# A change to a kernel

A Trainium2 kernel in raw Bass. Each change is traced through the code before it is run; then its result is given, and at the end why.

## The inputs

The reference program's inputs, by name, type and shape:

~~~text
x: float32 [4, 256, 256]
ctx_2048: float32 [4, 512, 256]
mask_Bx1xSxS2_ff0: float32 [4, 1, 256, 512]
mask_BxS2_bf1: bool [4, 512]
mask_BxS2_ik0: int32 [4, 512]
L0_xattn_ln1_scale: float32 [256]
L0_xattn_ln1_offset: float32 [256]
L0_xattn_wq1: float32 [256, 2048]
L0_xattn_bq1: float32 [2048]
L0_xattn_wk1: float32 [256, 2048]
L0_xattn_bk1: float32 [2048]
L0_xattn_wv1: float32 [256, 2048]
L0_xattn_bv1: float32 [2048]
L0_xattn_wo1: float32 [2048, 256]
L0_xattn_bo1: float32 [256]
L0_xattn_bias_k1: float32 [1, 1, 16, 128]
L0_xattn_bias_v1: float32 [1, 1, 16, 128]
L0_xattn_ln2_scale: float32 [256]
L0_xattn_ln2_offset: float32 [256]
L0_xattn_wq2: float32 [256, 2048]
L0_xattn_bq2: float32 [2048]
L0_xattn_wk2: float32 [256, 2048]
L0_xattn_bk2: float32 [2048]
L0_xattn_wv2: float32 [256, 2048]
L0_xattn_bv2: float32 [2048]
L0_xattn_wo2: float32 [2048, 256]
L0_xattn_bo2: float32 [256]
L0_xattn_bias_k2: float32 [1, 1, 16, 128]
L0_xattn_bias_v2: float32 [1, 1, 16, 128]
L0_xattn_ln_mlp_scale: float32 [256]
L0_xattn_ln_mlp_offset: float32 [256]
L0_xattn_w_fc1: float32 [256, 1024]
L0_xattn_b_fc1: float32 [1024]
L0_xattn_w_fc2: float32 [1024, 256]
L0_xattn_b_fc2: float32 [256]
L1_xattn_Wq: float32 [256, 256]
L1_xattn_bq: float32 [256]
L1_xattn_Wk: float32 [256, 64]
L1_xattn_bk: float32 [64]
L1_xattn_Wv: float32 [256, 64]
L1_xattn_bv: float32 [64]
L1_xattn_Wo: float32 [256, 256]
L1_xattn_bo: float32 [256]
L1_xattn_gamma: float32 [256]
L1_xattn_beta: float32 [256]
L2_xattn_Wq: float32 [256, 256]
L2_xattn_Wk: float32 [256, 256]
L2_xattn_Wv: float32 [256, 256]
L2_xattn_Wo: float32 [256, 256]
L2_xattn_ln_gamma: float32 [256]
L2_xattn_ln_beta: float32 [256]
L2_xattn_gate: float32 [1]
L3_xattn_q_w: float32 [256, 256]
L3_xattn_q_b: float32 [256]
L3_xattn_kv_w: float32 [256, 512]
L3_xattn_kv_b: float32 [512]
L3_xattn_out_w: float32 [256, 256]
L3_xattn_out_b: float32 [256]
L3_xattn_postnorm_w: float32 [256]
L3_xattn_mlp_w1: float32 [256, 1024]
L3_xattn_mlp_b1: float32 [1024]
L3_xattn_mlp_w2: float32 [1024, 256]
L3_xattn_mlp_b2: float32 [256]
~~~

## The kernel

This version passes the check below. Parts that the changes do not touch are left out, as marked.

~~~python
import numpy as np
import concourse.bass as bass
from concourse import mybir
from contextlib import ExitStack
FP32 = mybir.dt.float32
FP32R = mybir.dt.float32r
INT32 = mybir.dt.int32
UINT8 = mybir.dt.uint8
ALU = mybir.AluOpType
ACT = mybir.ActivationFunctionType
AX = mybir.AxisListType
P = 128
B, Q, S, D = 4, 256, 512, 256
T = B * Q
C = B * S
XT = T // P
KD = D // P
QT = Q // P
ST = S // P
# ... lines 20 to 23 left out
PACK_COLS = 8
# ... lines 25 to 29 left out
def mm3(pe, out, lh, ll, rh, rl, start, stop):
    pe.matmul(out, lh, rh, start=start, stop=False)
    pe.matmul(out, lh, rl, start=False, stop=False)
    return pe.matmul(out, ll, rh, start=False, stop=stop)
# ... lines 34 to 45 left out
def semaphores(nc, ctx, prefix=""):
    taken = []
    def clear():
        nc.clear_and_free_semaphores(taken)
        nc.all_engine_barrier()
    def make(name):
        taken.append(nc.alloc_semaphore(prefix + name))
        return taken[-1]
    ctx.callback(clear)
    return make
class Shared:
    def __init__(self, nc, ctx):
        sb = lambda n, s, d=FP32: ctx.enter_context(nc.sbuf_tensor(n, s, d))
        self.ident = sb("ident", [P, P])
        self.xs = sb("xs", [P, XT, D])
        self.ctx_hi = sb("ctx_hi", [P, KD, C], FP32R)
        self.ctx_lo = sb("ctx_lo", [P, KD, C], FP32R)
        self.bank = [ctx.enter_context(nc.psum_tensor(f"bank{i}", [P, 2, 512], FP32)) for i in range(4)]
    def one(self, n):
        return self.bank[n // 2][:, n % 2, :]
# ... lines 66 to 68 left out
        sem = semaphores(nc, ctx)
# ... lines 70 to 73 left out
        block = ctx.enter_context(nc.Block())
        @block.sync
        def _(sp):
            for b in range(B):
                sp.dma_start(ctok[:, b * ST:(b + 1) * ST, :],
                             ctx_dram[b * S:(b + 1) * S, :].rearrange("(t p) d -> p t d", p=P)).then_inc(ctx_loaded[b], 16)
            sp.dma_start(sh.xs[:], x_dram.rearrange("(t p) d -> p t d", p=P)).then_inc(x_loaded, 16)
            sp.wait_ge(x_loaded, 16)
        @block.gpsimd
        def _(pool):
            pool.memset(sh.ident[:], 0.0).then_inc(ident_ready, 1)
            pool.wait_ge(ident_ready, 1)
            pool.affine_select(out=sh.ident[:], in_=sh.ident[:], compare_op=ALU.not_equal, fill=1.0, base=0,
                               pattern=[[-1, P]], channel_multiplier=1).then_inc(ident_ready, 1)
# ... lines 88 to 100 left out
        def _(act):
            for n in range(B * KD):
                b, k = n // KD, n % KD
                act.wait_ge(turned, n + 1)
                act.activation(sh.ctx_hi[:, k, b * S:(b + 1) * S], sh.one(n % 8), ACT.Copy).then_inc(high_ready, 1)
        @block.vector
        def _(dve):
            for n in range(B * KD):
                b, k = n // KD, n % KD
                dve.wait_ge(high_ready, n + 1)
                dve.tensor_tensor(sh.ctx_lo[:, k, b * S:(b + 1) * S], sh.one(n % 8),
                                  sh.ctx_hi[:, k, b * S:(b + 1) * S].bitcast(FP32), ALU.subtract).then_inc(low_ready, 1)
class Steps:
    def __init__(self, per, ahead=0):
        self.per, self.ahead = per, ahead
# ... lines 116 to 128 left out
def attention0(nc, sh, packs, ln_cols, u_init, wq_dram, lk_dram, bq_lk_dram, passes=2, pairs=NP0):
    NC, NM = len(CHUNKS0), len(MIXES0)
    n_chunk = {x: n for n, x in enumerate(CHUNKS0)}
# ... lines 132 to 141 left out
    with ExitStack() as ctx:
        sb = lambda n, s, d=FP32: ctx.enter_context(nc.sbuf_tensor(n, s, d))
        sem = semaphores(nc, ctx)
        raw = sb("raw", [P, PACK_W])
        w_hi, w_lo = sb("w_hi", [P, 8, D], FP32R), sb("w_lo", [P, 8, D], FP32R)
        cols = sb("cols", [P, PACK_COLS])
# ... lines 148 to 167 left out
        NPB = 4
        neg_max, total, learned_e, denom = (sb(n, [P, NPB]) for n in ("neg_max", "total", "learned_e", "denom"))
# ... lines 170 to 184 left out
        block = ctx.enter_context(nc.Block())
        s_bank = lambda g: sh.one(g % 3)
        t_bank = lambda g: sh.one(3 + g % 2)
# ... lines 188 to 357 left out
            def scores(it, g):
                b, hh, qt = g // 4, g // 2 % 2, g % 2
                if g % 2 == 0:
                    pe.wait_ge(chunk_ready, CH1.after(it, n_chunk[f"k{hh}", b]))
                pe.wait_ge(exp_ready, TILE1.after(it, tile_before(g)))
                mm3(pe, s_bank(g), q_hi[:, b % 2, hh, qt * P:(qt + 1) * P], q_lo[:, b % 2, hh, qt * P:(qt + 1) * P],
                    k_hi[:, b % 2, hh, :], k_lo[:, b % 2, hh, :], True, True).then_inc(scores_ready, 1)
            def turn(it, g):
                pe.wait_ge(probs_ready, TILE.after(it, g))
                pe.wait_ge(pt_ready, TILE1.after(it, g - 2))
                for s in range(ST):
                    last = pe.transpose(t_bank(g)[:, s * P:(s + 1) * P], probs[:, g % NPB, s * P:(s + 1) * P], sh.ident[:])
                last.then_inc(turned, 1)
# ... lines 371 to 653 left out
class Small:
    def __init__(self, name, heads, hd, kv_heads, keys, scale, mix_from, early_from, early_step):
        self.name, self.NH, self.HD, self.KVH, self.SK, self.scale = name, heads, hd, kv_heads, keys, scale
# ... lines 657 to 661 left out
        self.W = 2 * D + 2 * self.KF
        self.GT = 8 * self.UQ
        self.KT = keys // P
        self.parts = 1 if keys <= 512 else 2
        self.PW = keys // self.parts
# ... lines 667 to 669 left out
        VC = {32: 4, 16: 2}[heads]
# ... lines 671 to 681 left out
        last = 2 * self.UQ - 1
# ... lines 683 to 688 left out
        chunks = self.v_chunks + self.early
        self.n_chunk = {x: n for n, x in enumerate(chunks)}
# ... lines 691 to 694 left out
L2 = Small("l2", 16, 16, 16, 512, 0.25, 5, 7, 2)
L3 = Small("l3", 16, 16, 16, 768, 1.0 / 16, 4, 9, 3)
ROWS = 65
MASKED = 1e30
def small_attention(nc, sh, L, k_src, weights, cols_dram, rows_dram, mask_dram, gate_dram, dest):
    HD, UQ, GT, KH, SK, KT, PW = L.HD, L.UQ, L.GT, L.KH, L.SK, L.KT, L.PW
# ... lines 701 to 708 left out
    src_hi, src_lo = k_src
    with ExitStack() as ctx:
        sb = lambda n, s, d=FP32: ctx.enter_context(nc.sbuf_tensor(L.name + n, s, d))
        sem = semaphores(nc, ctx, L.name)
        w_raw = sb("w_raw", [P, KD, L.W])
        w_hi, w_lo = sb("w_hi", [P, KD, L.W], FP32R), sb("w_lo", [P, KD, L.W], FP32R)
        cols = sb("cols", [P, 4])
        rows = sb("rows", [P, L.KF + D])
        gate = sb("gate", [P, 1])
        x_b = sb("x_b", [P, QT, D])
        src = [sb(f"src_{n}", [P, KD, S + Q], FP32R) for n in ("hi", "lo")]
        q_full = sb("q_full", [P, KD, Q])
        q_part = [sb(f"q_{n}", [P, KD, Q], FP32R) for n in ("hi", "lo")]
        k_part = [sb(f"k_{n}", [P, L.KK, SK], FP32R) for n in ("hi", "lo")]
        q_stack = [sb(f"q_stack{i}", [ROWS, 4, Q], FP32R) for i in range(2)]
        k_stack = [sb(f"k_stack{i}", [ROWS, KH, SK], FP32R) for i in range(2)]
        values = sb("values", [P, KT, L.KVH, 32])
        pt = sb("pt", [P, 2, 4, KT, P])
# ... lines 727 to 729 left out
            mask_raw = sb("mask_raw", [B, S], mask_dram.dtype)
            mask_bias = sb("mask_bias", [B, S])
# ... lines 732 to 734 left out
        neg_max = sb("neg_max", [P, L.NPB])
        av_sb = sb("av_sb", [P, P])
        inv = sb("inv", [P, 4])
        attn, result = (w_raw[:, i, 0:QT * D].rearrange("p (t d) -> p t d", t=QT) for i in range(2))
        attn_hi, attn_lo = sb("attn_hi", [P, KD, Q], FP32R), sb("attn_lo", [P, KD, Q], FP32R)
        q_rows = nc.dram_tensor(L.name + "_q_rows", (B, 2, D, Q), FP32).ap()
        k_rows = nc.dram_tensor(L.name + "_k_rows", (B, 2, L.KF, SK), FP32).ap()
# ... lines 742 to 749 left out
        stack_loaded = (stack_loaded0, stack_loaded1)
        keys_stored = (keys_stored0, keys_stored1)
        pt_copied = (pt_copied_dve, pt_copied_act)
        NSM = 2 + (L is L2)
        STACKS_SET, SETUP = 6, 9
        block = ctx.enter_context(nc.Block())
# ... lines 756 to 900 left out
            def scores(it, g):
                qd, qt, h = g // 8, g // 4 % 2, g % 4
                if g % 8 == 0:
                    pe.wait_ge(stack_loaded[qd % 2], stack_count(it, qd))
                pe.wait_ge(max_ready, TILE.after(it, g - L.NSB))
                for c in range(L.parts):
                    last = pe.matmul(s_bank(g)[:, c, :], q_stack[qd % 2][:, h, qt * P:(qt + 1) * P],
                                     k_stack[qd % 2][:, h % KH, c * PW:(c + 1) * PW], start=True, stop=True)
                last.then_inc(scores_ready, 1)
            def turn(it, g):
                pe.wait_ge(exp_ready, TILE.after(it, g))
                for c in range(L.parts):
                    m = part_of(g, c)
                    pe.wait_ge(pt_copied[m % 2], PARTS.after(it, m // 2 - 1))
                    for s in range(TP):
                        last = pe.transpose(sh.one(4 + m % 2)[:, s * P:(s + 1) * P],
                                            probs[:, g % L.NPB, (c * TP + s) * P:(c * TP + s + 1) * P], sh.ident[:])
                    last.then_inc(turned, 1)
# ... lines 919 to 996 left out
            def exp(it, g):
                act.wait_ge(max_ready, TILE.after(it, g))
                to = probs[:, g % L.NPB, :].rearrange("p (c k) -> p c k", c=L.parts)
                at = neg_max[:, g % L.NPB:g % L.NPB + 1]
                act.activation(to, to, ACT.Exp, bias=at,
                               scale=-1.0).then_inc(exp_ready, 1)
# ... lines 1003 to 1058 left out
        def _(dve):
# ... lines 1060 to 1104 left out
            def mix(it, x):
                kind, j = x
                n = MIX.after(it, L.n_mix[x])
                if kind == "back":
                    dve.wait_ge(mix_done, n)
                    by_head = m_bank[:, 0:P].rearrange("p (h d) -> p h d", h=4)
                    dve.reciprocal(inv[:], by_head[:, :, HD]).then_inc(inv_ready, 1)
                    dve.wait_ge(inv_ready, it * halves + j + 1)
                    at = (j // 2) * 4 * HD
# ... lines 1114 to 1120 left out
                elif kind == "out":
# ... lines 1122 to 1127 left out
                    at = bass.ds(it * QT, QT)
# ... lines 1129 to 1153 left out
            for k in range(KD):
                for n in range(2):
                    dve.wait_ge(w_high, 2 * k + n + 1)
                    part = slice(n * (L.W // 2), (n + 1) * (L.W // 2))
                    dve.tensor_tensor(w_lo[:, k, part], w_raw[:, k, part], w_hi[:, k, part].bitcast(FP32), ALU.subtract)\
                       .then_inc(w_split, 1)
            dve.wait_ge(small_loaded, NSM * 16)
            if L is not L2:
                dve.memset(gate[:], 1.0).then_inc(gate_ready, 1)
            dve.wait_ge(gate_ready, 1)
            dve.tensor_scalar(cols[:, 0:2], cols[:, 0:2], L.scale, None, ALU.mult).then_inc(cols_ready, 1)
            for x in L.early:
                chunk(-1, x, start=True)
                if x[0] == "x" and key_mask:
                    dve.wait_ge(mask_loaded, 16)
                    dve.tensor_scalar(mask_bias[:], mask_raw[:], 0.0, -MASKED, ALU.is_equal, ALU.mult).then_inc(mask_row_steps, 1)
            dve.wait_ge(setup_done, SETUP)
            if not key_mask:
                next_mask(0)
            for g in range(L.max_ahead):
                tile_max(0, g)
            round_of(0, first=True)
            with dve.Fori(1, B - 1) as b:
                round_of(b)
# ... lines 1178 to 1183 stand in the diff
    for i, t in enumerate(tiles):
        dve.wait_ge(stats_done, i + 1)
        dve.bn_aggr(mv[:, t, :], stats[:, t, :]).then_inc(mv_ready, 1)
def norm_stream_and_context(nc, sh, rows_dram, ctx_dram, cols_dram, out_hi, out_lo):
    CT = C // P
    with ExitStack() as ctx:
        sb = lambda n, s, d=FP32: ctx.enter_context(nc.sbuf_tensor("n2" + n, s, d))
        sem = semaphores(nc, ctx, "n2")
        rows = sb("rows", [P, 2 * D])
        x_stats, x_mv = sb("x_stats", [P, XT, 6]), sb("x_mv", [P, XT, 2])
        x_var, x_root, x_rstd, x_newton = (sb("x_" + n, [P, XT]) for n in ("var", "root", "rstd", "newton"))
        (rows_loaded, x_stats_done, x_mv_ready, x_var_ready, x_root_ready, x_rstd_steps, x_normed, x_scaled_pool,
         x_scaled_dve) = map(sem, ("rows_loaded x_stats_done x_mv_ready x_var_ready x_root_ready x_rstd_steps x_normed "
                                   "x_scaled_pool x_scaled_dve").split())
        ctok = sb("ctok", [P, CT, D])
        cols = sb("cols", [P, 2, KD])
# ... lines 1200 to 1202 left out
        cols_loaded, stats_done, mv_ready, var_ready, root_ready, rstd_steps, normed, turned, scaled, high, split = map(
            sem, "cols_loaded stats_done mv_ready var_ready root_ready rstd_steps normed turned scaled high split".split())
        ctx_loaded = [sem(f"ctx_loaded{b}") for b in range(B)]
        block = ctx.enter_context(nc.Block())
        @block.sync
        def _(sp):
            sp.dma_start(rows[:], rows_dram.partition_broadcast(P)).then_inc(rows_loaded, 16)
            for b in range(B):
                sp.dma_start(ctok[:, b * ST:(b + 1) * ST, :],
                             ctx_dram[b * S:(b + 1) * S, :].rearrange("(t p) d -> p t d", p=P)).then_inc(ctx_loaded[b], 16)
            sp.dma_start(cols[:], cols_dram).then_inc(cols_loaded, 16)
        @block.tensor
        def _(pe):
            for n in range(B * KD):
                b, k = n // KD, n % KD
                pe.wait_ge(normed, (b + 1) * ST)
                for t in range(ST):
                    last = pe.transpose(sh.one(n)[:, t * P:(t + 1) * P],
                                        ctok[:, b * ST + t, k * P:(k + 1) * P], sh.ident[:])
                last.then_inc(turned, 1)
        @block.scalar
        def _(act):
            act.wait_ge(x_var_ready, 1)
            act.activation(x_root[:], x_var[:], ACT.Sqrt).then_inc(x_root_ready, 1)
            for b in range(B):
                at = slice(b * ST, (b + 1) * ST)
# ... lines 1229 to 1231 left out
            for n in range(B * KD):
# ... lines 1233 to 1236 left out
                act.activation(full[:, n % 2, :], sh.one(n), ACT.Identity, scale=cols[:, 0, k:k + 1],
                               bias=cols[:, 1, k:k + 1]).then_inc(scaled, 1)
        @block.gpsimd
        def _(pool):
# ... lines 1241 to 1252 left out
        def _(dve):
# ... lines 1254 to 1290 left out
FT = FF // P
def mlp(nc, sh, name, tokens, gelu, rms, eps, w1_dram, w2_dram, cols_dram, b2_dram, out_dram=None):
    HT = T // 2
    with ExitStack() as ctx:
        sb = lambda n, s, d=FP32: ctx.enter_context(nc.sbuf_tensor(name + n, s, d))
        sem = semaphores(nc, ctx, name)
        w1_raw, w2_raw = sb("w1_raw", [P, KD, FF]), sb("w2_raw", [P, FT, D])
        w1 = [sb(f"w1_{n}", [P, KD, FF], FP32R) for n in ("hi", "lo")]
        w2 = [sb(f"w2_{n}", [P, FT, D], FP32R) for n in ("hi", "lo")]
        cols = sb("cols", [P, FT + 2 * KD])
# ... lines 1301 to 1305 left out
        h = [sb(f"h_{n}", [P, KD, T], FP32R) for n in ("hi", "lo")]
        a_full = sb("a_full", [P, 2, HT])
        a = [sb(f"a_{n}", [P, FT, HT], FP32R) for n in ("hi", "lo")]
# ... lines 1309 to 1312 left out
        block = ctx.enter_context(nc.Block())
# ... lines 1314 to 1327 left out
        parts = [[w1[j][:, i // 2, i % 2 * 512:(i % 2 + 1) * 512] for i in range(4)] +
                 [w2[j][:, 2 * i:2 * i + 2, :] for i in range(4)] for j in range(2)]
        @block.gpsimd
        def _(pool):
            for i in range(8):
                pool.wait_ge(w_high, i + 1)
                pool.tensor_tensor(parts[1][i], raw[i], parts[0][i].bitcast(FP32), ALU.subtract).then_inc(w_split, 1)
# ... lines 1335 to 1395 left out
        def _(dve):
# ... lines 1397 to 1415 left out
            for n in range(4):
                half, k = n // 2, n % 2
                to = [h[j][:, k, half * HT:(half + 1) * HT] for j in range(2)]
# ... lines 1419 to 1425 left out
            for half in range(2):
# ... lines 1427 to 1435 left out
                for t in range(4):
# ... lines 1437 to 1439 left out
                    dve.tensor_tensor(sh.xs[:, n, :], sh.one(n % 4)[:, 0:D], sh.xs[:, n, :], ALU.add).then_inc(added, 1)
def layer0_packs(get):
    packs = np.zeros((2 * NP0 + 1, P, PACK_W), np.float32)
    for a in range(2):
        w = {n: get(f"w{n}{a + 1}") for n in "qkvo"}
        small = [get(f"bq{a + 1}"), get(f"bk{a + 1}"), get(f"bias_v{a + 1}").reshape(-1), get(f"bv{a + 1}")]
        for hp in range(NP0):
            to, heads = packs[a * NP0 + hp], slice(hp * 2 * HD0, (hp + 1) * 2 * HD0)
# ... lines 1448 to 1455 left out
def layer0_consts(get):
# ... lines 1457 to 1461 left out
    lk = np.stack([get(f"bias_k{a}").reshape(-1) for a in (1, 2)])
    bq_lk = np.stack([np.stack([get(f"bq{a}").reshape(H0, HD0), get(f"bias_k{a}").reshape(H0, HD0)], 1) for a in (1, 2)])
    return np.ascontiguousarray(ln), u, wq, lk, bq_lk
def by_partition(*vectors):
    return np.concatenate([v.reshape(-1, P).T for v in vectors], 1)
def small_columns(bq, bk):
    cols = np.zeros((P, 4), np.float32)
    cols[:, 0:2] = by_partition(bq)
    if bk.size < P:
        cols[:bk.size, 2] = bk
# ... lines 1472 to 1477 stand in the diff
    l2 = lambda n: get("L2_xattn_" + n)
    l3 = lambda n: get("L3_xattn_" + n)
    zero = np.zeros(D, np.float32)
    side = lambda *w: np.concatenate(w, 1)
    row = lambda *v: np.concatenate(v)[None]
    ln, u, wq, lk, bq_lk = layer0_consts(l0)
    a = dict(x=get("x").reshape(T, D), ctx=get("ctx_2048").reshape(C, D),
             packs=layer0_packs(l0), ln=ln, u=u, wq=wq, lk=lk, bq_lk=bq_lk,
             fc1=l0("w_fc1"), fc2=l0("w_fc2"), fc2_bias=row(l0("b_fc2")),
             fc_cols=by_partition(l0("b_fc1"), l0("ln_mlp_scale"), l0("ln_mlp_offset")),
# ... lines 1488 to 1498 stand in the diff
    return {n: np.ascontiguousarray(v) for n, v in a.items()}
def build(nc, ins, out):
    with ExitStack() as ctx:
        sh = Shared(nc, ctx)
        load_stage(nc, sh, ins["x"], ins["ctx"])
        attention0(nc, sh, ins["packs"], ins["ln"], ins["u"], ins["wq"], ins["lk"], ins["bq_lk"])
        mlp(nc, sh, "m0", sh.xs, ACT.Gelu, False, EPS0, ins["fc1"], ins["fc2"], ins["fc_cols"], ins["fc2_bias"])
        small_attention(nc, sh, L1, (sh.ctx_hi, sh.ctx_lo), ins["l1_w"], ins["l1_cols"], ins["l1_rows"], ins["l1_mask"],
                        None, sh.xs)
# ... lines 1508 to 1517 stand in the diff
def kernel(**inputs):
    import concourse.bacc as _bacc
    from concourse.bass_utils import run_bass_kernel_spmd as _run
    arrays = layouts(lambda n: np.asarray(inputs[n]))
    nc = _bacc.Bacc("TRN2", target_bir_lowering=False, num_devices=1)
    ins = {n: nc.dram_tensor(f"in_{n}_dram", a.shape, mybir.dt.from_np(a.dtype), kind="ExternalInput").ap()
           for n, a in arrays.items()}
    out = nc.dram_tensor("out_0_dram", (T, D), FP32, kind="ExternalOutput").ap()
    build(nc, ins, out)
    r = _run(nc, [{f"in_{n}_dram": a for n, a in arrays.items()}], core_ids=[0])
    return r.results[0]["out_0_dram"].reshape(B, Q, D)
~~~

## The check

Each version is built for the chip and then run in the instruction-level simulator with its race detector on. The run must end, and the outputs must be finite and agree with the reference within bounds. A version can fail by a data race, a semaphore race, a deadlock, NaN or inf, wrong values, a read of memory that it has not written, or a refusal by the build. The simulator fills memory that was never written with NaN and refuses most reads of bytes that still belong to an earlier tile.

## Change 1, to the kernel above

~~~diff
--- before.py
+++ after.py
@@ -1178,6 +1178,493 @@
             round_of(B - 1, last=True)
             for g in sorted(L.late_at):
                 mix(B - 1, L.late_at[g])
+class Masked:
+    def __init__(self, name, keys, scale):
+        self.name, self.SK, self.scale = name, keys, scale
+        self.KT = keys // P
+        self.U = self.KT // 2
+        self.NS = 4 * self.U
+        self.SX = keys - S
+        self.W = 4 * D
+        self.PW = keys if keys <= 512 else keys // 2
+        self.parts = keys // self.PW
+        segs = [("ctx", 0, S)] + ([("x", S, self.SX)] if self.SX else [])
+        order = [("x", 0), ("x", 1)]
+        for b in range(B):
+            order += [("q", b)] + [("k", b, kk, seg) for kk in range(KD) for seg in segs]
+            order += [("v", b, c) for c in range(self.KT // 2)] + ([("x", b + 2)] if b + 2 < B else [])
+        self.chunks = order
+        self.n_chunk = {x: n for n, x in enumerate(order)}
+        self.segs = segs
+M2 = Masked("l2", 512, 0.25)
+M3 = Masked("l3", 768, 1.0 / 16)
+NH, HD, H8 = 16, 16, 8
+ROWS_S, ROWS_T = 49, 51
+NG = 4 * B
+def key_masked_attention(nc, sh, L, k_src, weights, cols_dram, rows_dram, mask_dram, gate_dram, dest):
+    SK, KT, U, NS, PW = L.SK, L.KT, L.U, L.NS, L.PW
+    src_hi, src_lo = k_src
+    gated = gate_dram is not None
+    with ExitStack() as ctx:
+        sb = lambda n, s, d=FP32: ctx.enter_context(nc.sbuf_tensor(L.name + n, s, d))
+        sem = semaphores(nc, ctx, L.name)
+        w_raw = sb("w_raw", [P, KD, L.W])
+        w_hi, w_lo = sb("w_hi", [P, KD, L.W], FP32R), sb("w_lo", [P, KD, L.W], FP32R)
+        cols = sb("cols", [P, 4])
+        rows = sb("rows", [P, 2 * D])
+        gate = sb("gate", [P, 1])
+        x_t = [sb(f"x_t_{n}", [P, KD, T], FP32R) for n in ("hi", "lo")]
+        q_full = sb("q_full", [P, KD, Q])
+        q_part = [sb(f"q_{n}", [P, KD, Q], FP32R) for n in ("hi", "lo")]
+        k_part = [sb(f"k_{n}", [P, KD, SK], FP32R) for n in ("hi", "lo")]
+        q_stack = [sb(f"q_stack{i}", [P, 2, Q], FP32R) for i in range(4)]
+        k_stack = [sb(f"k_stack{i}", [P, 2, SK], FP32R) for i in range(4)]
+        values = sb("values", [P, B, KT, NH, 32])
+        pt = [sb(f"pt{i}", [P, 4, 2, Q]) for i in range(2)]
+        pt.append(w_raw[:].rearrange("p k w -> p (k w)").rearrange("p (h s q) -> p h s q", h=4, s=2))
+        late = sb("late", [P, 3 * D])
+        attn, av_sb = late[:, 0:QT * D].rearrange("p (t d) -> p t d", t=QT), late[:, QT * D:QT * D + Q]
+        mask_bias = late[0:B, 0:SK].rearrange("b (o k) -> b o k", o=1)
+        mask_words = S // 4 if mask_dram.dtype == UINT8 else S
+        mask_raw = pt[0][0:B, :, :, :].rearrange("b h s q -> b (h s q)")[:, 0:mask_words].bitcast(mask_dram.dtype)
+        neg_max = sb("neg_max", [P, 2, 8])
+        shift = [s[0:8, 0, 0:P] for s in x_t]
+        inv = sb("inv", [P, QT, 4])
+        result = q_full
+        attn_hi, attn_lo = q_part
+        q_rows = nc.dram_tensor(L.name + "_q_rows", (B, KD, 3 * HD * H8, Q), FP32).ap()
+        k_rows = nc.dram_tensor(L.name + "_k_rows", (B, KD, ROWS_S * H8, SK), FP32).ap()
+        names = ("weights_loaded small_loaded mask_loaded mask_ready mask_stored w_high w_split setup_done values_blank cols_ready gate_ready "
+                 "chunk_done chunk_high chunk_used q_high q_stored k_stored0 k_stored1 "
+                 "stack_loaded0 stack_loaded1 stack_loaded2 stack_loaded3 scores_done max_done shift_turned shift_high shift_ready shift_loaded "
+                 "st_done exp_done av_done av_copied back_done inv_ready back_used turn_done attn_high attn_ready out_done out_used result_ready")
+        (weights_loaded, small_loaded, mask_loaded, mask_ready, mask_stored, w_high, w_split, setup_done, values_blank, cols_ready, gate_ready,
+         chunk_done, chunk_high, chunk_used, q_high, q_stored, k_stored0, k_stored1,
+         stack_loaded0, stack_loaded1, stack_loaded2, stack_loaded3, scores_done, max_done, shift_turned, shift_high, shift_ready, shift_loaded,
+         st_done, exp_done, av_done, av_copied, back_done, inv_ready, back_used, turn_done, attn_high, attn_ready, out_done, out_used,
+         result_ready) = map(sem, names.split())
+        k_stored = (k_stored0, k_stored1)
+        stack_loaded = (stack_loaded0, stack_loaded1, stack_loaded2, stack_loaded3)
+        block = ctx.enter_context(nc.Block())
+        N_CHUNKS = len(L.chunks)
+        n_high = [sum(x[0] != "v" for x in L.chunks[:n + 1]) for n in range(N_CHUNKS)]
+        NSM = 2 + gated
+        NSC = 8 // (1 if L.parts == 2 else 2)
+        av_bank = sh.one(7)[:, 0:Q]
+        s_pair = lambda n: sh.bank[n % 2][:]
+        ring, ring_index = [], {}
+        for G in range(NG + 4):
+            for s in range(NS):
+                if 0 <= G - 2 < NG:
+                    ring.append(("st", G - 2, s))
+                if s == 2 and 0 <= G - 1 < NG:
+                    ring.append(("shift", G - 1))
+                if s == 5 and 0 <= G - 3 < NG:
+                    ring.append(("back", G - 3))
+                if s == NS - 1 and 0 <= G - 3 < NG and (G - 3) % 4 == 3:
+                    ring.append(("turn", (G - 3) // 4))
+                if s == 3 and 0 <= G - 4 < NG and (G - 4) % 4 == 3:
+                    ring.append(("out", (G - 4) // 4))
+        for n, use in enumerate(ring):
+            ring_index[use] = n
+        t_bank = lambda use: sh.one(4 + ring_index[use] % 3)
+        back_bank = lambda G: t_bank(("back", G))[:, 0:2 * P]
+        shift_bank = lambda G: t_bank(("shift", G))[0:8, 0:P]
+        def bank_free(engine, use):
+            n = ring_index[use]
+            if n < 3:
+                return
+            before = ring[n - 3]
+            if before[0] == "st":
+                engine.wait_ge(exp_done, before[1] * NS + before[2] + 1)
+            elif before[0] == "shift":
+                engine.wait_ge(shift_ready, before[1] + 1)
+            elif before[0] == "back":
+                engine.wait_ge(back_used, before[1] + 1)
+            elif before[0] == "turn":
+                engine.wait_ge(attn_ready, before[1] + 1)
+            else:
+                engine.wait_ge(out_used, before[1] + 1)
+        head_order = (0, 2, 1, 3)
+        pair_of = lambda h: (h // 2 * 64, h % 2)
+        unit = lambda G, u: G * U + u
+        av_slots = {4 * (i // 2) + 5 + 2 * (i % 2): i for i in range(KT)}
+        def key_tile(b, t, n=1):
+            if t * P < S:
+                return [s[:, :, b * S + t * P:b * S + (t + n) * P] for s in (src_hi, src_lo)]
+            at = b * Q + t * P - S
+            return [s[:, :, at:at + n * P] for s in x_t]
+        @block.sync
+        def _(sp):
+            def load_stacks(G):
+                b, kk, h8 = G // 4, G // 2 % 2, G % 2 * 4
+                if G % 4 == 0:
+                    sp.wait_ge(q_stored, (b + 1) * 48)
+                if G % 2 == 0:
+                    sp.wait_ge(k_stored[kk], (b + 1) * 48 * len(L.segs))
+                if G >= 4:
+                    sp.wait_ge(st_done, (G - 3) * NS)
+                for half in range(2):
+                    at = h8 + 2 * half
+                    sp.dma_start(k_stack[G % 4][half * 64:half * 64 + ROWS_S, :, :].bitcast(FP32),
+                                 k_rows[b, kk].rearrange("(r h) k -> r h k", h=H8)[:, at:at + 2, :]).then_inc(stack_loaded[G % 4], 16)
+                    sp.dma_start(q_stack[G % 4][half * 64:half * 64 + 3 * HD, :, :].bitcast(FP32),
+                                 q_rows[b, kk].rearrange("(r h) q -> r h q", h=H8)[:, at:at + 2, :]).then_inc(stack_loaded[G % 4], 16)
+            def load_shift(G):
+                sp.wait_ge(shift_ready, G + 1)
+                for half in range(2):
+                    for n in range(2):
+                        row = half * 64 + ROWS_S + n
+                        sp.dma_start(q_stack[G % 4][row:row + 1, :, :].bitcast(FP32),
+                                     shift[n][half * 4:half * 4 + 4, :].bitcast(FP32)).then_inc(shift_loaded, 16)
+            sp.dma_start(w_raw[:], weights.rearrange("(k p) w -> p k w", p=P)).then_inc(weights_loaded, 16)
+            sp.dma_start(mask_raw, mask_dram).then_inc(mask_loaded, 16)
+            sp.wait_ge(mask_ready, 2)
+            for kk in range(KD):
+                sp.dma_start(k_rows[:, kk, 3 * HD * H8:, :], mask_bias.broadcast_to([B, H8, SK])).then_inc(mask_stored, 16)
+            sp.wait_ge(mask_stored, 32)
+            sp.wait_ge(setup_done, 8)
+            for b in range(B):
+                sp.wait_ge(chunk_used, L.n_chunk["q", b] + 1)
+                for r in range(3):
+                    sp.dma_start(q_rows[b, :, r * P:(r + 1) * P, :].rearrange("k p q -> p k q"),
+                                 q_part[r // 2][:].bitcast(FP32)).then_inc(q_stored, 16)
+                for kk in range(KD):
+                    for seg in L.segs:
+                        _, at, n = seg
+                        sp.wait_ge(chunk_used, L.n_chunk["k", b, kk, seg] + 1)
+                        for r in range(3):
+                            sp.dma_start(k_rows[b, kk, r * P:(r + 1) * P, at:at + n],
+                                         k_part[r % 2][:, kk, at:at + n].bitcast(FP32)).then_inc(k_stored[kk], 16)
+                if b == 0:
+                    for G in range(3):
+                        load_stacks(G)
+            for G in range(NG):
+                load_shift(G)
+                if G + 3 < NG:
+                    load_stacks(G + 3)
+        @block.gpsimd
+        def _(pool):
+            def blank_values(b):
+                pool.memset(values[:, b], 0.0).then_inc(values_blank, 1)
+                pool.wait_ge(values_blank, 2 * b + 1)
+                pool.memset(values[:, b, :, :, HD:HD + 1], 1.0).then_inc(values_blank, 1)
+            pool.memset(mask_bias, 0.0).then_inc(mask_ready, 1)
+            blank_values(0)
+            for i in range(4):
+                pool.memset(q_stack[i][:].bitcast(FP32), 1.0).then_inc(setup_done, 1)
+                pool.memset(k_stack[i][:].bitcast(FP32), 1.0).then_inc(setup_done, 1)
+            for b in range(1, B):
+                blank_values(b)
+            for b in range(B):
+                pool.wait_ge(out_used, b + 1)
+                at = slice(b * QT, (b + 1) * QT)
+                pool.tensor_tensor(dest[:, at, :], result[:], sh.xs[:, at, :], ALU.add).then_inc(result_ready, 1)
+        @block.tensor
+        def _(pe):
+            def chunk(n):
+                kind, b = L.chunks[n][0:2]
+                bank = sh.one(n % 8)
+                if n >= 8:
+                    pe.wait_ge(chunk_used, n - 7)
+                if kind == "x":
+                    for k in range(KD):
+                        for t in range(QT):
+                            last = pe.transpose(bank[:, k * Q + t * P:k * Q + (t + 1) * P],
+                                                sh.xs[:, b * QT + t, k * P:(k + 1) * P], sh.ident[:])
+                elif kind == "q":
+                    pe.wait_ge(w_split, 4)
+                    pe.wait_ge(chunk_used, L.n_chunk["x", b] + 1)
+                    for half in range(KD):
+                        at = slice(half * P, (half + 1) * P)
+                        for k in range(KD):
+                            last = mm3(pe, bank[:, half * Q:(half + 1) * Q], w_hi[:, k, at], w_lo[:, k, at],
+                                       x_t[0][:, k, b * Q:(b + 1) * Q], x_t[1][:, k, b * Q:(b + 1) * Q], k == 0, k == KD - 1)
+                elif kind == "k":
+                    kk, (_, key, width) = L.chunks[n][2:]
+                    at = slice(D + kk * P, D + (kk + 1) * P)
+                    hi, lo = key_tile(b, key // P, width // P)
+                    for k in range(KD):
+                        last = mm3(pe, bank[:, 0:width], w_hi[:, k, at], w_lo[:, k, at], hi[:, k, :], lo[:, k, :], k == 0, k == KD - 1)
+                else:
+                    at = slice(2 * D, 3 * D)
+                    for t in range(2):
+                        hi, lo = key_tile(b, 2 * L.chunks[n][2] + t)
+                        for k in range(KD):
+                            last = mm3(pe, bank[:, t * D:(t + 1) * D], hi[:, k, :], lo[:, k, :], w_hi[:, k, at], w_lo[:, k, at],
+                                       k == 0, k == KD - 1)
+                last.then_inc(chunk_done, 1)
+            def scores(G, i):
+                pair, qt = i // 2, i % 2
+                n = G * 4 + i
+                if i == 0:
+                    pe.wait_ge(stack_loaded[G % 4], (G // 4 + 1) * 64)
+                if L.parts == 1:
+                    if n >= 2:
+                        pe.wait_ge(max_done, n - 1)
+                    for half in range(2):
+                        at = slice(half * 64, half * 64 + ROWS_S)
+                        pe.matmul(s_pair(n)[:, half, :], q_stack[G % 4][at, pair, qt * P:(qt + 1) * P],
+                                  k_stack[G % 4][at, pair, :], start=True, stop=True).then_inc(scores_done, 1)
+                else:
+                    for half in range(2):
+                        at = slice(half * 64, half * 64 + ROWS_S)
+                        if n >= 1:
+                            pe.wait_ge(max_done, 2 * n + half - 1)
+                        for c in range(2):
+                            last = pe.matmul(sh.bank[half][:, c, 0:PW], q_stack[G % 4][at, pair, qt * P:(qt + 1) * P],
+                                             k_stack[G % 4][at, pair, c * PW:(c + 1) * PW], start=True, stop=True)
+                        last.then_inc(scores_done, 1)
+            def shift_rows(G):
+                pe.wait_ge(max_done, (G + 1) * NSC)
+                bank_free(pe, ("shift", G))
+                pe.matmul(shift_bank(G), neg_max[:, G % 2, :], sh.ident[:], start=True, stop=True).then_inc(shift_turned, 1)
+            def scores_turned(G, s):
+                u, h = s // 4, head_order[s % 4]
+                base, pair = pair_of(h)
+                if s == 0:
+                    pe.wait_ge(shift_loaded, (G + 1) * 64)
+                bank_free(pe, ("st", G, s))
+                rows_of = slice(base, base + ROWS_T)
+                for k in range(2):
+                    at = slice((2 * u + k) * P, (2 * u + k + 1) * P)
+                    last = pe.matmul(t_bank(("st", G, s))[:, k * Q:(k + 1) * Q], k_stack[G % 4][rows_of, pair, at],
+                                     q_stack[G % 4][rows_of, pair, :], start=True, stop=True)
+                last.then_inc(st_done, 1)
+            def av(G, i):
+                pe.wait_ge(exp_done, G * NS + (i // 2 + 1) * 4)
+                if i == 0 and G > 0:
+                    pe.wait_ge(av_copied, G)
+                for h in range(4):
+                    last = pe.matmul(av_bank[h * 32:(h + 1) * 32, :], values[:, G // 4, i, G % 4 * 4 + h, :],
+                                     pt[unit(G, i // 2) % 3][:, h, i % 2, :], start=i == 0, stop=i == KT - 1)
+                last.then_inc(av_done, 1)
+            def back(G):
+                pe.wait_ge(av_copied, G + 1)
+                bank_free(pe, ("back", G))
+                for qt in range(QT):
+                    last = pe.transpose(back_bank(G)[:, qt * P:(qt + 1) * P], av_sb[:, qt * P:(qt + 1) * P], sh.ident[:])
+                last.then_inc(back_done, 1)
+            def turn(b):
+                pe.wait_ge(back_used, 4 * b + 4)
+                bank_free(pe, ("turn", b))
+                for k in range(KD):
+                    for t in range(QT):
+                        last = pe.transpose(t_bank(("turn", b))[:, k * Q + t * P:k * Q + (t + 1) * P],
+                                            attn[:, t, k * P:(k + 1) * P], sh.ident[:])
+                last.then_inc(turn_done, 1)
+            def outward(b):
+                pe.wait_ge(attn_ready, b + 1)
+                bank_free(pe, ("out", b))
+                at = slice(3 * D, 4 * D)
+                for t in range(QT):
+                    for k in range(KD):
+                        last = mm3(pe, t_bank(("out", b))[:, t * D:(t + 1) * D],
+                                   attn_hi[:, k, t * P:(t + 1) * P], attn_lo[:, k, t * P:(t + 1) * P],
+                                   w_hi[:, k, at], w_lo[:, k, at], k == 0, k == KD - 1)
+                last.then_inc(out_done, 1)
+            for n in range(N_CHUNKS):
+                chunk(n)
+            pe.wait_ge(chunk_used, N_CHUNKS)
+            pe.wait_ge(values_blank, 2 * B)
+            pair_slots = {0: 0, 2: 1, 4: 2, 6: 3} if L.parts == 1 else {0: 0, 3: 1, 6: 2, 9: 3}
+            for G in range(NG + 4):
+                for s in range(NS):
+                    if 0 <= G - 2 < NG:
+                        scores_turned(G - 2, s)
+                    if G < NG and s in pair_slots:
+                        scores(G, pair_slots[s])
+                    for late in range(2):
+                        if s + late * NS in av_slots and 0 <= G - 2 - late < NG:
+                            av(G - 2 - late, av_slots[s + late * NS])
+                    if s == 2 and 0 <= G - 1 < NG:
+                        shift_rows(G - 1)
+                    if s == 5 and 0 <= G - 3 < NG:
+                        back(G - 3)
+                    if s == NS - 1 and 0 <= G - 3 < NG and (G - 3) % 4 == 3:
+                        turn((G - 3) // 4)
+                    if s == 3 and 0 <= G - 4 < NG and (G - 4) % 4 == 3:
+                        outward((G - 4) // 4)
+        @block.scalar
+        def _(act):
+            def chunk(n):
+                kind, b = L.chunks[n][0:2]
+                bank = sh.one(n % 8)
+                if kind != "v":
+                    act.wait_ge(chunk_done, n + 1)
+                if kind == "x":
+                    act.activation(x_t[0][:, :, b * Q:(b + 1) * Q], bank.rearrange("p (k q) -> p k q", k=KD), ACT.Copy)\
+                       .then_inc(chunk_high, 1)
+                elif kind == "q":
+                    if b == 0:
+                        act.wait_ge(cols_ready, 1)
+                    if b >= 1:
+                        act.wait_ge(chunk_used, L.n_chunk["q", b - 1] + 1)
+                    for half in range(KD):
+                        last = act.activation(q_full[:, half, :], bank[:, half * Q:(half + 1) * Q], ACT.Identity,
+                                              bias=cols[:, half:half + 1], scale=L.scale)
+                    last.then_inc(chunk_high, 1)
+                elif kind == "k":
+                    kk, (_, key, width) = L.chunks[n][2:]
+                    if b >= 1:
+                        act.wait_ge(k_stored[kk], b * 48 * len(L.segs))
+                    act.activation(k_part[0][:, kk, key:key + width], bank[:, 0:width], ACT.Identity,
+                                   bias=cols[:, 2 + kk:3 + kk]).then_inc(chunk_high, 1)
+            def exp(G, s):
+                u, h = s // 4, head_order[s % 4]
+                act.wait_ge(st_done, G * NS + s + 1)
+                n = unit(G, u)
+                if n >= 3:
+                    act.wait_ge(av_done, (n - 2) * 2)
+                if n == 0:
+                    act.wait_ge(mask_ready, 2)
+                if n == 2:
+                    act.wait_ge(w_split, 4)
+                act.activation(pt[n % 3][:, h, :, :], t_bank(("st", G, s)).rearrange("p (s q) -> p s q", s=2), ACT.Exp)\
+                   .then_inc(exp_done, 1)
+            act.dma_start(cols[:], cols_dram).then_inc(small_loaded, 16)
+            act.dma_start(rows[:], rows_dram.partition_broadcast(P)).then_inc(small_loaded, 16)
+            if gated:
+                act.dma_start(gate[:], gate_dram.partition_broadcast(P)).then_inc(small_loaded, 16)
+            act.wait_ge(weights_loaded, 16)
+            for k in range(KD):
+                for n in range(2):
+                    part = slice(n * (L.W // 2), (n + 1) * (L.W // 2))
+                    act.activation(w_hi[:, k, part], w_raw[:, k, part], ACT.Copy).then_inc(w_high, 1)
+            if gated:
+                act.wait_ge(small_loaded, NSM * 16)
+                act.activation(gate[:], gate[:], ACT.Tanh).then_inc(gate_ready, 1)
+            for n in range(N_CHUNKS):
+                chunk(n)
+            for G in range(NG + 4):
+                for s in range(NS):
+                    if s == 4 and 0 <= G - 3 < NG:
+                        act.wait_ge(av_done, (G - 2) * KT)
+                        if G - 3 > 0:
+                            act.wait_ge(back_done, G - 3)
+                        else:
+                            act.wait_ge(mask_stored, 32)
+                        act.activation(av_sb, av_bank, ACT.Copy).then_inc(av_copied, 1)
+                    if s == 3 and 0 <= G - 1 < NG:
+                        act.wait_ge(shift_turned, G)
+                        if G > 1:
+                            act.wait_ge(shift_loaded, (G - 1) * 64)
+                        act.activation(shift[0], shift_bank(G - 1), ACT.Copy).then_inc(shift_high, 1)
+                    if s == 0 and 0 <= G - 4 < NG and (G - 4) % 4 == 3:
+                        b = (G - 4) // 4
+                        act.wait_ge(turn_done, b + 1)
+                        if b:
+                            act.wait_ge(out_done, b)
+                        else:
+                            act.wait_ge(q_stored, B * 48)
+                        act.activation(attn_hi[:], t_bank(("turn", b)).rearrange("p (k q) -> p k q", k=KD), ACT.Copy)\
+                           .then_inc(attn_high, 1)
+                    if 0 <= G - 2 < NG:
+                        exp(G - 2, s)
+        @block.vector
+        def _(dve):
+            def chunk(n):
+                kind, b = L.chunks[n][0:2]
+                bank = sh.one(n % 8)
+                if kind == "v":
+                    dve.wait_ge(chunk_done, n + 1)
+                else:
+                    dve.wait_ge(chunk_high, n_high[n])
+                if kind == "x":
+                    dve.tensor_tensor(x_t[1][:, :, b * Q:(b + 1) * Q], bank.rearrange("p (k q) -> p k q", k=KD),
+                                      x_t[0][:, :, b * Q:(b + 1) * Q].bitcast(FP32), ALU.subtract).then_inc(chunk_used, 1)
+                elif kind == "q":
+                    if b >= 1:
+                        dve.wait_ge(q_stored, b * 48)
+                    dve.tensor_copy(q_part[0][:], q_full[:]).then_inc(q_high, 1)
+                    dve.wait_ge(q_high, b + 1)
+                    dve.tensor_tensor(q_part[1][:], q_full[:], q_part[0][:].bitcast(FP32), ALU.subtract).then_inc(chunk_used, 1)
+                elif kind == "k":
+                    kk, (_, key, width) = L.chunks[n][2:]
+                    at = slice(key, key + width)
+                    dve.scalar_tensor_tensor(k_part[1][:, kk, at], bank[:, 0:width], cols[:, 2 + kk:3 + kk],
+                                             k_part[0][:, kk, at].bitcast(FP32), ALU.add, ALU.subtract).then_inc(chunk_used, 1)
+                else:
+                    dve.wait_ge(values_blank, 2 * b + 2)
+                    t = 2 * L.chunks[n][2]
+                    for i in range(2):
+                        last = dve.tensor_tensor(values[:, b, t + i, :, 0:HD],
+                                                 bank[:, i * D:(i + 1) * D].rearrange("p (h d) -> p h d", d=HD),
+                                                 rows[:, 0:D].rearrange("p (h d) -> p h d", d=HD), ALU.add)
+                    last.then_inc(chunk_used, 1)
+            def maxima(G, i):
+                pair, qt = i // 2, i % 2
+                n = G * 4 + i
+                if G >= 2 and i == 0:
+                    dve.wait_ge(shift_turned, G - 1)
+                to = neg_max[:, G % 2, :].rearrange("p (h t) -> p h t", h=2)[:, :, pair * 2 + qt]
+                if L.parts == 1:
+                    dve.wait_ge(scores_done, 2 * n + 2)
+                    dve.tensor_reduce(to, s_pair(n), AX.X, ALU.max, negate=True).then_inc(max_done, 1)
+                else:
+                    for half in range(2):
+                        dve.wait_ge(scores_done, 2 * n + half + 1)
+                        dve.tensor_reduce(to[:, half:half + 1], sh.bank[half][:, :, 0:PW], AX.XY, ALU.max, negate=True)\
+                           .then_inc(max_done, 1)
+            for k in range(KD):
+                for n in range(2):
+                    dve.wait_ge(w_high, 2 * k + n + 1)
+                    part = slice(n * (L.W // 2), (n + 1) * (L.W // 2))
+                    dve.tensor_tensor(w_lo[:, k, part], w_raw[:, k, part], w_hi[:, k, part].bitcast(FP32), ALU.subtract)\
+                       .then_inc(w_split, 1)
+            dve.wait_ge(mask_loaded, 16)
+            dve.wait_ge(mask_ready, 1)
+            dve.tensor_scalar(mask_bias[:, 0, 0:S], mask_raw, 0.0, -MASKED, ALU.is_equal, ALU.mult).then_inc(mask_ready, 1)
+            dve.wait_ge(small_loaded, NSM * 16)
+            if not gated:
+                dve.memset(gate[:], 1.0).then_inc(gate_ready, 1)
+            dve.wait_ge(gate_ready, 1)
+            dve.tensor_scalar(cols[:, 0:2], cols[:, 0:2], L.scale, None, ALU.mult).then_inc(cols_ready, 1)
+            for n in range(N_CHUNKS):
+                chunk(n)
+            pair_slots = {0: 0, 2: 1, 4: 2, 6: 3} if L.parts == 1 else {0: 0, 3: 1, 6: 2, 9: 3}
+            for G in range(NG + 4):
+                for s in range(NS):
+                    if G < NG and s in pair_slots:
+                        maxima(G, pair_slots[s])
+                    if s == 3 and 0 <= G - 1 < NG:
+                        dve.wait_ge(shift_high, G)
+                        if G > 1:
+                            dve.wait_ge(shift_loaded, (G - 1) * 64)
+                        dve.tensor_tensor(shift[1], shift_bank(G - 1), shift[0].bitcast(FP32), ALU.subtract).then_inc(shift_ready, 1)
+                    if s == 6 and 0 <= G - 3 < NG:
+                        done = G - 3
+                        dve.wait_ge(back_done, done + 1)
+                        by_head = back_bank(done).rearrange("p (t h d) -> p t h d", t=QT, h=4)
+                        if done % 4 == 0 and done:
+                            dve.wait_ge(turn_done, done // 4)
+                        if not done:
+                            dve.wait_ge(mask_stored, 32)
+                        dve.reciprocal(inv[:], by_head[:, :, :, HD]).then_inc(inv_ready, 1)
+                        dve.wait_ge(inv_ready, done + 1)
+                        at = done % 4 * 4 * HD
+                        for t in range(QT):
+                            last = dve.tensor_tensor(attn[:, t, at:at + 4 * HD].rearrange("p (h d) -> p h d", h=4), by_head[:, t, :, 0:HD],
+                                                     inv[:, t, :].rearrange("p (h o) -> p h o", o=1).broadcast_to([P, 4, HD]), ALU.mult)
+                        last.then_inc(back_used, 1)
+                    if s == 1 and 0 <= G - 4 < NG and (G - 4) % 4 == 3:
+                        b = (G - 4) // 4
+                        dve.wait_ge(attn_high, b + 1)
+                        if b:
+                            dve.wait_ge(out_done, b)
+                        else:
+                            dve.wait_ge(q_stored, B * 48)
+                        dve.tensor_tensor(attn_lo[:], t_bank(("turn", b)).rearrange("p (k q) -> p k q", k=KD),
+                                          attn_hi[:].bitcast(FP32), ALU.subtract).then_inc(attn_ready, 1)
+                    if s == 5 and 0 <= G - 4 < NG and (G - 4) % 4 == 3:
+                        b = (G - 4) // 4
+                        dve.wait_ge(out_done, b + 1)
+                        if b:
+                            dve.wait_ge(result_ready, b)
+                        for t in range(QT):
+                            last = dve.scalar_tensor_tensor(result[:, t, :], t_bank(("out", b))[:, t * D:(t + 1) * D], gate[:],
+                                                            rows[:, D:2 * D], ALU.mult, ALU.add)
+                        last.then_inc(out_used, 1)
 def token_stats(dve, tokens, tiles, stats, mv, stats_done, mv_ready):
     for t in tiles:
         dve.bn_stats(stats[:, t, :], tokens[:, t, :]).then_inc(stats_done, 1)
@@ -1472,6 +1959,8 @@
     else:
         cols[:, 2:4] = by_partition(bk)
     return cols
+def head_minor(m):
+    return m.reshape(*m.shape[:-1], KD, H8, HD).swapaxes(-1, -2).reshape(m.shape)
 def layouts(get):
     l0 = lambda n: get("L0_xattn_" + n)
     l1 = lambda n: get("L1_xattn_" + n)
@@ -1488,11 +1977,11 @@
              l1_w=side(l1("Wq"), l1("Wk"), l1("Wv"), l1("Wo")), l1_cols=small_columns(l1("bq"), l1("bk")),
              l1_rows=row(l1("bv"), l1("bo")), l1_mask=get("mask_Bx1xSxS2_ff0").reshape(B, Q, S),
              l1_norm=row(l1("gamma"), l1("beta")),
-             l2_w=side(l2("Wq").T, l2("Wk").T, l2("Wv").T, l2("Wo").T), l2_cols=small_columns(zero, zero),
+             l2_w=side(head_minor(l2("Wq").T), head_minor(l2("Wk").T), l2("Wv").T, l2("Wo").T), l2_cols=small_columns(zero, zero),
              l2_rows=row(zero, zero), l2_mask=get("mask_BxS2_bf1").view(np.uint8), l2_gate=l2("gate")[None],
              l2_norm=np.stack([by_partition(l2("ln_gamma")), by_partition(l2("ln_beta"))], 1),
-             l3_w=side(l3("q_w"), l3("kv_w")[:, 0::2], l3("kv_w")[:, 1::2], l3("out_w")),
-             l3_cols=small_columns(l3("q_b"), l3("kv_b")[0::2]), l3_rows=row(l3("kv_b")[1::2], l3("out_b")),
+             l3_w=side(head_minor(l3("q_w")), head_minor(l3("kv_w")[:, 0::2]), l3("kv_w")[:, 1::2], l3("out_w")),
+             l3_cols=small_columns(head_minor(l3("q_b")), head_minor(l3("kv_b")[0::2])), l3_rows=row(l3("kv_b")[1::2], l3("out_b")),
              l3_mask=get("mask_BxS2_ik0"),
              mlp1=l3("mlp_w1"), mlp2=l3("mlp_w2"), mlp2_bias=row(l3("mlp_b2")),
              mlp_cols=by_partition(l3("mlp_b1"), l3("postnorm_w"), zero))
@@ -1508,10 +1997,10 @@
         with ExitStack() as of_layer2:
             normed = [of_layer2.enter_context(nc.sbuf_tensor(f"normed_{n}", [P, KD, C], FP32R)) for n in ("hi", "lo")]
             norm_stream_and_context(nc, sh, ins["l1_norm"], ins["ctx"], ins["l2_norm"], *normed)
-            small_attention(nc, sh, L2, normed, ins["l2_w"], ins["l2_cols"], ins["l2_rows"], ins["l2_mask"],
+            key_masked_attention(nc, sh, M2, normed, ins["l2_w"], ins["l2_cols"], ins["l2_rows"], ins["l2_mask"],
                             ins["l2_gate"], sh.xs)
         attended = ctx.enter_context(nc.sbuf_tensor("attended", [P, XT, D], FP32))
-        small_attention(nc, sh, L3, (sh.ctx_hi, sh.ctx_lo), ins["l3_w"], ins["l3_cols"], ins["l3_rows"], ins["l3_mask"],
+        key_masked_attention(nc, sh, M3, (sh.ctx_hi, sh.ctx_lo), ins["l3_w"], ins["l3_cols"], ins["l3_rows"], ins["l3_mask"],
                         None, attended)
         mlp(nc, sh, "m3", attended, ACT.Gelu_apprx_tanh, True, 1e-6, ins["mlp1"], ins["mlp2"], ins["mlp_cols"],
             ins["mlp2_bias"], out)
~~~

### Trace

1. Hunks in order.
   - The large insertion adds `Masked`, `M2`, `M3` and `key_masked_attention`. It brings new SBUF tensors, DRAM `q_rows`/`k_rows`, about forty semaphores, banks 0-3 for scores, a ring on banks 4-6 and bank 7 for `av`.
   - `head_minor` is a new host permutation.
   - `layouts` permutes the q and k weights and the l3 biases.
   - `build` calls the new function for layers 2 and 3.

2. Host layout. `head_minor` places column `kk*128 + d*8 + h`. Each q store puts part r at rows r*128, so `(r h) q -> r h q` gives row r*16+d for head h. q parts use `r // 2` (hi, hi, lo) and k parts `r % 2` (hi, lo, hi), which gives the three wanted products. Row 48 is 1.0 in q (memset, never loaded) and the mask in k (rows 384..391 of `k_rows`). Rows 49-50 are 1.0 in k and the shift in q. `ROWS_S=49` and `ROWS_T=51` agree.

3. Space for layer 3, bytes per partition.
   - Shared: 512 + 8192 + 32768 = 41472. `attended` adds 8192.
   - New tensors: w_raw 8192, w_hi/lo 16384, rows 2048, x_t 16384, q_full 2048, q_part 4096, k_part 12288, q_stack 8192, k_stack 24576, values 49152, pt 16384, late 3072. The small ones (cols 16, gate 4, neg_max 64, inv 32) are 116. Sum 162932.
   - Total 212596, against about 212,800. The Trainium skill's SBUF page gives about 208 KiB usable. It fits by about 200 bytes, from which rounding cols and gate up to 32 bytes takes 44. Any builder constants are not printed, so a little risk stays.
   - Layer 2, with 32768 for `normed`, comes to about 208500.

4. Aliases.
   - `pt[2]` is `w_raw`, 2048 words = 4*2*256. Its first write, n == 2, waits `w_split` 4.
   - `mask_raw` lies in `pt[0]`. Exp at n == 0 waits `mask_ready` 2, after the DVE read.
   - `mask_bias` lies in `late`. ACT's first `av_sb` and DVE's first `attn` write both wait `mask_stored` 32. The 768 columns of `late` hold SK=768, and the pool memset covers S..SK.
   - `attn_hi`/`attn_lo` are `q_part`: the first write waits `q_stored` 192 = 4*48, and later ones `out_done`.
   - `result` is `q_full`, whose last chunk use precedes; later rounds wait `result_ready`.
   - `shift` lies in `x_t`. Its writer waits `shift_turned`, which PE gives only after `chunk_used` N_CHUNKS and all its own chunk reads.

5. Chunks. PE chunk n waits `chunk_used >= n-7`, so the use of n-8 is over; DVE increments once per chunk of every kind. `n_high` counts the non-v chunks, which are exactly those ACT signals. q_full for b waits the q chunk of b-1; k_part[0] waits `k_stored` b*48*segs, the three 16-count stores per segment. x chunks precede their q, and `("x", b + 2)` follows v of b. Accumulation groups sharing a bank run one after another, so one `first_mm` does not break an open group.

6. Scores and maxima. One-part: n waits `max_done` n-1, so pair n-2, the last user of that double bank, was read. Two-part: (n, half) waits 2n+half-1, the count of (n-1, half). NSC is 4 and 8, matching the increments per G. `neg_max[G%2]` is rewritten after `shift_turned` G-1, the read of tile G-2. All eight columns are written before `shift_rows` reads them.

7. Shift. Row half*4 + pair*2 + qt holds 128 queries. The DMA takes four rows of 128 into one row `[1, 2, 256]`; element order pair, qt, q agrees. Does the unequal shape stop the build? Both sides name 512 elements; no printed line settles a shape test, so some risk remains. `shift_loaded` rises by 64 per G, and ACT and DVE wait the preceding 64s before rewriting. The next loads cannot start until PE has passed `scores_turned(G, 0)`, because `shift_rows(G+1)` follows it.

8. Stack slots. `load_stacks(G)` waits `st_done (G-3)*NS`, so tile G-4, same slot, is finished. `stack_loaded` gains four DMAs = 64, and PE waits (G//4+1)*64. The Trainium skill's DMA page requires the full count; it is taken whole and batches do not overlap. Order on sync at trip g: shift g, then stacks g+3, which needs turned tile g-1, done in PE trip g+1. Scores of g+3 come in trip g+3, so no cycle forms.

9. Ring on banks 4-6. The list and PE loop add st, shift, back, turn, out in the same order.
   - Middle trip, NS=8: st0 st1 st2 shift st3 st4 st5 back st6 st7. st5 needs shift's release: ACT at s=3 and DVE at s=3, neither needing st5. The next st0 needs `back_used`; DVE at s=6 needs back and the scores of s=6, both issued.
   - With turn: the next st2 needs `attn_ready`; ACT supplies high before exp 0, and DVE low at s=1 after maxima at s=0.
   - With out: shift st3 out st4 st5 back. Back needs `out_used`; DVE at s=5 has only maxima of s=4 before it.
   - The last turn is in trip NG+2 and the last out in NG+3, inside the range. No deadlock.

10. av and pt slots. Slots are 5,7,9,11 (and 13,15 for KT=6). The last falls at s=3 of the next trip, before ACT's copy at s=4, which waits (G-2)*KT. Exp unit n waits 2*(n-2), the two `av` calls of each unit through n-3. For U=3, n=3G+2, those come at s=1 and 3, ahead of s=8. PE's next `av` waits `av_copied` G, so bank 7 is not written during ACT's read. The four heads use separate quadrants, so their groups do not clear each other (PSUM page of the Trainium skill).

11. Bank conflicts elsewhere. In shift, DVE waits ACT's `shift_high`; in turn, `attn_high`. Row tiles 0 and 64 never write one bank unordered: score halves use different banks, and consecutive st tiles use different ring banks with exp between reuses.

12. Values. Column 16 is 1.0, so transposed column HD is the sum. All 32 columns are blanked first; DVE waits `values_blank` 2b+2. The turned matmul adds mask and minus the maximum before Exp, so exponents stay at or below about zero. The gate multiplies out before the bias; layer 2's biases are zero and layer 3's gate is 1. `dest` is written after `out_used`, when all x reads have passed.

13. Operands. GpSimd touches only SBUF; each DVE op has at most one PSUM tensor; partition starts are 0, 32, 64 and 96, except the DMA rows, which have no such limit here.

14. No certain fault was met. The remaining risks are the narrow margin and the reshaping shift DMA. The riskiest new access is that DMA's source in `x_t`, closed by `act.wait_ge(shift_loaded, (G - 1) * 64)` and its DVE twin. The forecast is a pass.

Verdict before the run: it passes the check (chance of passing: 77 in 100).

### Result

The version passed the check. It also gave the right result on a Trainium2 chip.

## Why change 1 passed

A near version failed with a semaphore race:

~~~text
SemaphoreRace: PE (I-13125) waits for semaphore $118 l2stack_loaded >= 64, which can be met by SP (I-12655) (incremented it to 16), SP (I-12656) (incremented it to 32), SP (I-12657) (incremented it to 48), SP (I-12658) (incremented it to 64) and also by SP (I-12664) (incremented it to 144), SP (I-12665) (incremented it to 160), SP (I-12666) (incremented it to 176), SP (I-12667) (incremented it to 192): on hardware the wait may pass after either.
~~~

From that version to this one (the hunks that bear on the fault; 6 others are left out):

~~~diff
--- before.py
+++ after.py
@@ -1237,12 +1237,13 @@
         names = ("weights_loaded small_loaded mask_loaded mask_ready mask_stored w_high w_split setup_done values_blank cols_ready gate_ready "
                  "chunk_done chunk_high chunk_used q_high q_stored k_stored0 k_stored1 "
-                 "stack_loaded scores_done max_done shift_turned shift_high shift_ready shift_loaded "
+                 "stack_loaded0 stack_loaded1 stack_loaded2 stack_loaded3 scores_done max_done shift_turned shift_high shift_ready shift_loaded "
                  "st_done exp_done av_done av_copied back_done inv_ready back_used turn_done attn_high attn_ready out_done out_used result_ready")
         (weights_loaded, small_loaded, mask_loaded, mask_ready, mask_stored, w_high, w_split, setup_done, values_blank, cols_ready, gate_ready,
          chunk_done, chunk_high, chunk_used, q_high, q_stored, k_stored0, k_stored1,
-         stack_loaded, scores_done, max_done, shift_turned, shift_high, shift_ready, shift_loaded,
+         stack_loaded0, stack_loaded1, stack_loaded2, stack_loaded3, scores_done, max_done, shift_turned, shift_high, shift_ready, shift_loaded,
          st_done, exp_done, av_done, av_copied, back_done, inv_ready, back_used, turn_done, attn_high, attn_ready, out_done, out_used,
          result_ready) = map(sem, names.split())
         k_stored = (k_stored0, k_stored1)
+        stack_loaded = (stack_loaded0, stack_loaded1, stack_loaded2, stack_loaded3)
         block = ctx.enter_context(nc.Block())
         N_CHUNKS = len(L.chunks)
@@ -1299,7 +1308,7 @@
                     at = h8 + 2 * half
                     sp.dma_start(k_stack[G % 4][half * 64:half * 64 + ROWS_S, :, :].bitcast(FP32),
-                                 k_rows[b, kk].rearrange("(r h) k -> r h k", h=H8)[:, at:at + 2, :]).then_inc(stack_loaded, 16)
+                                 k_rows[b, kk].rearrange("(r h) k -> r h k", h=H8)[:, at:at + 2, :]).then_inc(stack_loaded[G % 4], 16)
                     sp.dma_start(q_stack[G % 4][half * 64:half * 64 + 3 * HD, :, :].bitcast(FP32),
-                                 q_rows[b, kk].rearrange("(r h) q -> r h q", h=H8)[:, at:at + 2, :]).then_inc(stack_loaded, 16)
+                                 q_rows[b, kk].rearrange("(r h) q -> r h q", h=H8)[:, at:at + 2, :]).then_inc(stack_loaded[G % 4], 16)
             def load_shift(G):
                 sp.wait_ge(shift_ready, G + 1)
@@ -1390,5 +1399,5 @@
                 n = G * 4 + i
                 if i == 0:
-                    pe.wait_ge(stack_loaded, (G + 1) * 64)
+                    pe.wait_ge(stack_loaded[G % 4], (G // 4 + 1) * 64)
                 if L.parts == 1:
                     if n >= 2:
~~~

The easiest place to break was the prefetch of stacks. For `b == 0`, SP runs `load_stacks` for G = 0, 1 and 2 with no wait on an earlier stack's arrival, so several batches are in flight.

In the near version all batches raised one `stack_loaded`, and PE waited `(G + 1) * 64`. The message shows PE waiting for 64, which four SP increments reaching 64 can meet, and so can four later ones reaching 144 to 192. By count the latter are likely the G = 2 batch; the message does not name G = 1. The Trainium skill's DMA page gives the rule: two DMAs in flight on one semaphore can fill each other's count, so each in-flight slot needs its own.

Here the loads end `.then_inc(stack_loaded[G % 4], 16)` and PE waits `(G // 4 + 1) * 64`. The semaphore's next batch is G + 4. It first meets `sp.wait_ge(st_done, (G - 3) * NS)`, which for G + 4 is `(G + 1) * NS`. That requires turned tile G, which PE issues after its wait for stack G. So only one batch per semaphore is open, and 64 means all four loads landed. The near version also differs in six hunks that are not printed here; the message names only `stack_loaded`.

The trace in hindsight. The forecast was right. Step 8 decided it: it pairs four DMAs = 64 per slot with `st_done (G-3)*NS` and the full-count rule. The closing step named the `shift` source as riskiest, although the near run failed on the stack loads.

Step 9, "DVE at s=5 has only maxima of s=4 before it", is false: in that trip `attn_lo` at s=1, the shift subtraction at s=3 and the other maxima slots also come first. All depend on work PE has already issued, so no cycle follows. Step 9 worked only NS=8; for layer 3, NS=12 and st8, not the next st0, waits for `back_used`.

Step 3's totals, 212596 and 208500, recount. The result settles its narrow margin and step 7's doubt about the unequal DMA shapes.

To carry over. When a change keeps several DMA batches in flight at once in rotating slots, check that each slot has its own semaphore and that its next batch waits for work issued after the previous batch's consumer wait, or for the previous batch's full count.
